# A change to a kernel

A Trainium2 kernel in raw Bass for eight cores. Each change is traced through the code before it is run; then its result is given, and at the end why.

## The inputs

From the reference program:

~~~python
kernel_name = 'mk_conv_seq_d2_conv_nchw512_594d44'
~~~

The reference program's inputs, by name, type and shape, before any split over the cores:

~~~text
x: float32 [8, 512, 32, 32]
L0_conv_w_qkv: float32 [1536, 512]
L0_conv_w_proj: float32 [512, 512]
L0_conv_gamma: float32 [512]
L0_conv_beta: float32 [512]
L1_conv_norm_w: float32 [512]
L1_conv_norm_b: float32 [512]
L1_conv_qkv_w: float32 [1536, 512]
L1_conv_qkv_b: float32 [1536]
L1_conv_proj_w: float32 [512, 512]
L1_conv_proj_b: float32 [512]
~~~

## The kernel

This version passes the check below. Parts that the changes do not touch are left out, as marked.

~~~python
import math
from contextlib import ExitStack
import concourse.bass as bass
import concourse.mybir as mybir
import numpy as np
F32 = mybir.dt.float32
F16 = mybir.dt.float16
ALU = mybir.AluOpType
ACT = mybir.ActivationFunctionType
AX = mybir.AxisListType
CORES = 8
LAYERS = 2
P = 128
HALF = 64
COLS = 512
GROUP = 64
EPS = 1e-5
WEIGHT_SCALE = 16.0
SHIFT_UNIT = 1024.0
HEADROOM = 256.0
SLOTS = 32
QK_FIRST = (3, 1, 1)
OPEN_V_FROM = 2
OPEN_MAX_SLOTS = (0, 4)
B_SLOTS = ((5, 12), (1, 12), (0, 12), (0, 10))
SHIFT_B = (12, 12, 12, 12)
A_SLOTS = ((15, 28), (13, 27), (13, 27))
SHIFT_A = (28, 28, 27)
# ... lines 29 to 35 stand in the diff
OPEN_WEIGHT_MAXIMA = {1: 0, 3: 1, 5: 2, 7: 3}
X_SUM_PAIR = 3
X_SUM_SLOTS = {18: 0, 20: 1, 22: 2, 24: 3}
X_SQUARE_SLOTS = {13: 0, 17: 1, 21: 2, 25: 3}
QKV, PROJ = "qkv", "proj"
# ... lines 41 to 47 left out
def build_program():
    C, N = 512, 1024
    CT = C // P
    PAIRS = CT
    MT = N // P
    NH = N // COLS
    QT = COLS // P
    PW = 3 * P
    ATT = PAIRS * SLOTS
    UNITS = ATT // MT
    RING = 4
    EXP_SCALE = float(HALF) ** -0.5 / WEIGHT_SCALE ** 2
    UNSCALE = 1.0 / WEIGHT_SCALE ** 2
    SHIFT_BONUS = math.log(HEADROOM) / EXP_SCALE / SHIFT_UNIT
    VW, VL = 136, 72
# ... lines 63 to 69 left out
    items = []
    for L in range(LAYERS):
        items += [("v", L, 0, 1)]
        for p in range(PAIRS):
            if p < PAIRS - 1:
                items += [("qk", L, p + 1, k) for k in range(4)]
            else:
                items += [("v", L, p, 1)]
            if p:
# ... lines 79 to 91 stand in the diff
        for part in range(2):
            maxima += [("max", L, 0, 0, nt, mh) for nt in range(part * QT, (part + 1) * QT) for mh in range(2)]
            maxima += [("shift", L, 0, 0, part)]
        for p in range(PAIRS):
# ... lines 96 to 98 left out
    MAX_INDEX = {m: n for n, m in enumerate(maxima)}
    SHIFTS = {m: n for n, m in enumerate(m for m in maxima if m[0] == "shift")}
    def side_slots(p):
        looks = p < PAIRS - 1
        maxes = {t: [] for t in range(SLOTS)}
        first, to = B_SLOTS[p]
# ... lines 105 to 107 left out
        products = {t: [] for t in range(SLOTS)}
        evict = {t: [] for t in range(SLOTS)}
# ... lines 110 to 126 left out
        def deal(its, size, first, last):
            pieces = [(it, k) for it in its for k in range(size)]
            for t, (k0, k1) in spread(len(pieces), first, last).items():
                parts = {}
                for it, k in pieces[k0:k1]:
# ... lines 132 to 144 stand in the diff
        return (it[0], L, *it[1:])
    Q0, Q1, K0, K1 = ("q", 0), ("q", 1), ("k", 0), ("k", 1)
    OPEN_MADE = {it: n for n, it in enumerate([Q0, K0, K1, Q1, "v"])}
    open_acts = [("high", Q0, 0), ("high", K0, 0), ("high", K1, 0), ("high", K0, 1), ("high", K1, 1),
                 ("whole", K0), ("whole", K1), ("high", Q0, 1), ("whole", Q0), ("high", Q1, 0), ("whole", Q1),
# ... lines 150 to 153 left out
    OPEN_REST = {it: n for n, it in enumerate(open_rests)}
    ACTS, LOWS, RESTS = len(open_acts), len(open_lows), len(open_rests)
    WEIGHTS = {(*at, t): (name, k) for at, name, slots in WEIGHT_SETS for k, t in enumerate(slots)}
    in_time = [((QKV, 0, p), k) for p in range(2) for k in range(CT)] + [WEIGHTS[at] for at in sorted(WEIGHTS)]
    W_DONE = {it: n + 1 for n, it in enumerate(in_time)}
    with ExitStack() as ctx:
        def sb(name, shape, dt):
            return ctx.enter_context(nc.sbuf_tensor(name, shape, dt))
        def bank(name):
            return ctx.enter_context(nc.psum_tensor(name, [P, COLS], F32))
        def sem(name):
            return ctx.enter_context(nc.semaphore(name))
# ... lines 166 to 169 left out
        x_f32 = sb("x_f32", [P, CT, N], F32)
        x_hi = sb("x_hi", [P, CT, N], F16)
        x_lo = sb("x_lo", [P, CT, N], F16)
# ... lines 173 to 179 left out
        p_lo = sb("p_lo", [P, 2, MT, COLS], F16)
        h_f32 = xy = p_f32
        assert (RING, 2 * COLS) == (CT, N)
        o_pair = sb("o_pair", [P, MT, P], F32)
        o_hi = sb("o_hi", [P, CT, N], F16)
        o_lo = sb("o_lo", [P, CT, N], F16)
        o_hi_f32, o_lo_f32 = (t[:, :, :].rearrange("p c n -> p (c n)").bitcast(F32) for t in (o_hi, o_lo))
# ... lines 187 to 193 stand in the diff
        params = sb("params", [P, 8 * CT], F32)
        no_bias = sb("no_bias", [P, 1], F32)
        qkv_bias, proj_bias = params[:, 0:3 * CT], params[:, 3 * CT:4 * CT]
        gain = (params[:, 4 * CT:5 * CT], params[:, 6 * CT:7 * CT])
        offset = (params[:, 5 * CT:6 * CT], params[:, 7 * CT:8 * CT])
# ... lines 199 to 207 stand in the diff
        square = [sb(f"square{n}", [P, CT], F32) for n in range(2)]
        var = [sb(f"var{n}", [P, CT], F32) for n in range(2)]
        rstd = [sb(f"rstd{n}", [P, CT], F32) for n in range(2)]
# ... lines 211 to 214 left out
        res_bias = sb("res_bias", [P, CT], F32)
        minus_half = sb("minus_half", [P, CT], F32)
        s_bank = [bank("s_bank0"), bank("s_bank1")]
        m_bank = [bank("m_bank0"), bank("m_bank1")]
        o_bank = [bank("o_bank0"), bank("o_bank1")]
        g_bank = [bank("g_bank0"), bank("g_bank1")]
        open_bank = {Q0: o_bank[0], Q1: o_bank[1], K0: g_bank[0], K1: g_bank[1], "v": s_bank[1]}
        x_loaded = [sem(f"x_loaded{k}") for k in range(CT)]
        w_loaded = [sem(f"w_loaded{k}") for k in range(CT)]
        pair_loaded = [sem(f"pair_loaded{p}") for p in range(1, PAIRS)]
        next_loaded = [sem(f"next_loaded{n}") for n in range(2)]
        proj_loaded, params_loaded = sem("proj_loaded"), sem("params_loaded")
        const_step, const_ready, params_ready = sem("const_step"), sem("const_ready"), sem("params_ready")
# ... lines 228 to 234 stand in the diff
        rows_joined = sem("rows_joined")
        shift_placed = [sem("shift_placed0"), sem("shift_placed1")]
        late_shift_placed = sem("late_shift_placed")
# ... lines 238 to 246 stand in the diff
        rstd_ready = [sem(f"rstd_ready{n}") for n in range(2)]
        norm_ready = sem("norm_ready")
        out_ready, stored = sem("out_ready"), sem("stored")
        block = ctx.enter_context(nc.Block())
        def own(h):
            return slice(h * HALF, (h + 1) * HALF)
        def shift_row(h):
            return HALF if h == 0 else 0
        def half_cols(nh):
            return slice(nh * COLS, (nh + 1) * COLS)
# ... lines 257 to 263 stand in the diff
            return y[:, :, :].rearrange("p a n -> p (a n)")[:, (p - 2) * CT * PW:(p - 1) * CT * PW]\
                .rearrange("p (k n) -> p k n", k=CT)
        def pair_cols(p):
            return slice(p * PW, (p + 1) * PW)
# ... lines 268 to 271 left out
        def bias(L, column, rows=slice(0, P)):
            return qkv_bias[rows, column:column + 1] if L else no_bias[rows, :]
        POOL_RESTS = ATT // 2 - 1
# ... lines 275 to 283 left out
        def _(sp):
# ... lines 285 to 335 left out
            for k in range(CT):
                sp.dma_start(stage(0, 0)[:, k, :], w_qkv[0][k * P:(k + 1) * P, pair_cols(0)]).then_inc(w_loaded[k], 16)
                sp.dma_start(x_f32[:, k, :], x[k * P:(k + 1) * P, :]).then_inc(x_loaded[k], 16)
# ... lines 339 to 341 left out
                    .then_inc(pair_loaded[p - 1], 16)
            load_proj(0, 0)
            open_layer(0)
# ... lines 345 to 352 stand in the diff
        @block.gpsimd
        def _(pool):
            steps = [0]
            def step(ins):
                steps[0] += 1
                ins.then_inc(const_step, 1)
# ... lines 359 to 384 left out
            def open_layer(L):
                for n, it in enumerate(open_rests):
                    what = it if it == "v" else it[0]
                    if n:
                        pool.wait_ge(open_rest, L * RESTS + n)
                    pool.wait_ge(open_act, L * ACTS + max(OPEN_ACT[("whole", what)],
                                                          OPEN_ACT[("high", "v") if it == "v" else ("high", *it)]) + 1)
                    if it == "v":
                        ins = pool.tensor_tensor(v[:, 0, 0:QT, :, VL:VL + HALF],
                                                 open_whole["v"].rearrange("p (m h d) -> p m h d", m=QT, h=2),
                                                 v[:, 0, 0:QT, :, 0:HALF], ALU.subtract)
                    else:
                        (which, nh), h = open_part(what), it[1]
                        upper, lower, rows = ((q_a, q_b, own(h)), (k_a, k_a, own(1 - h)))[which]
                        ins = pool.tensor_tensor(lower[rows, 0, h, half_cols(nh)], open_whole[what][own(h), :],
                                                 upper[own(h), 0, h, half_cols(nh)], ALU.subtract)
                    ins.then_inc(open_rest, 1)
                pool.wait_ge(open_rest, (L + 1) * RESTS)
# ... lines 403 to 420 stand in the diff
            x_rest(2)
            open_layer(1)
            low_parts(1)
        @block.tensor
        def _(pe):
# ... lines 426 to 428 left out
            def v_terms(p, mt):
                rows, terms = slice(mt * P, (mt + 1) * P), []
# ... lines 431 to 434 left out
            def proj_terms(ot, nh, c0, c1):
                cols, terms = half_cols(nh), []
                for c in range(c0, c1):
                    wh, wl = w_hi[:, c, proj_cols(ot)], w_lo[:, c, proj_cols(ot)]
                    terms += [(wh, o_hi[:, c, cols]), (wh, o_lo[:, c, cols]), (wl, o_hi[:, c, cols])]
                return terms
            def claim(item):
                n = INDEX[item]
                if n >= 2:
                    pe.wait_ge(*free(items[n - 2]))
            def products(item, k0=0, k1=None):
                what, L, a, b = item
                g = bank_of(item)
                areas = [g[:, :]]
                if what == "qk":
                    terms = [t for k in range(CT) for t in qkv_terms(a, b // 2, k, half_cols(b % 2))]
# ... lines 451 to 458 stand in the diff
                    claim(item)
                for k in range(k0, k1):
                    last = pe.matmul(areas[k // run], *terms[k], start=(k % run == 0), stop=(k % run == run - 1))
                if k1 == len(terms):
                    last.then_inc(g_made, 1)
            def maximum(item):
                what, L, p, h, *rest = item
                n = MAX_INDEX[item]
                if n >= 2:
                    pe.wait_ge(max_read, n - 1)
                m = m_bank[n % 2]
                if what == "shift":
                    pe.wait_ge(rows_joined, SHIFTS[item] + 1)
# ... lines 472 to 483 stand in the diff
                    last = pe.transpose(g[:, j * P:(j + 1) * P], o_pair[:, half * QT + j, :], ident[:, :])
                last.then_inc(g_made, 1)
            def scores(L, T):
                p, h, nh, mt = T // SLOTS, (T % SLOTS) // (NH * MT), (T // MT) % NH, T % MT
# ... lines 488 to 492 left out
                if G >= 2:
                    pe.wait_ge(p_made, G - 1)
                if T % (NH * MT) == 0:
                    pe.wait_ge(shift_placed[h], 16 * (L * PAIRS + p + 1))
# ... lines 497 to 509 left out
            def weighted_sum(L, u, q):
                p, h, buf = u // 4, (u // 2) % 2, u % 2
                st, o, U = p % 2, o_bank[buf], L * UNITS + u
                if q == 0:
                    pe.wait_ge(p_rest, L * POOL_RESTS + (MT // 2) * (u + 1))
                    if U >= 2:
                        pe.wait_ge(o_read, U - 1)
                    if u == 0:
                        pe.wait_ge(open_rest, L * RESTS + OPEN_REST["v"] + 1)
                    if u % 4 == 0:
                        pe.wait_ge(*free(("v", L, p, 1)))
                c = q * (HALF + 1)
                for mt in range(MT):
                    hi, lo = p_hi[:, buf, mt, q * P:(q + 1) * P], p_lo[:, buf, mt, q * P:(q + 1) * P]
                    pe.matmul(o[:, c:c + HALF + 1], hi, v[:, st, mt, h, 0:HALF + 1], start=(mt == 0), stop=False)
                    pe.matmul(o[:, c:c + HALF], hi, v[:, st, mt, h, VL:VL + HALF], start=False, stop=False)
                    last = pe.matmul(o[:, c:c + HALF + 1], lo, v[:, st, mt, h, 0:HALF + 1], start=False,
                                     stop=(mt == MT - 1))
                if q == QT - 1:
                    last.then_inc(o_made, 1)
            def last_sum(L, mt):
                p, u = PAIRS - 1, UNITS - 1
                st, o, buf, h = p % 2, o_bank[u % 2], u % 2, 1
                if mt == 0:
                    pe.wait_ge(o_read, (L + 1) * UNITS - 2)
                if mt >= MT - 2:
                    pe.wait_ge(p_rest_last, 2 * L + mt - (MT - 2) + 1)
                elif mt % 2 == 0:
                    pe.wait_ge(p_rest, L * POOL_RESTS + (MT // 2) * u + mt // 2 + 1)
                for q in range(QT):
                    c, first, last = q * (HALF + 1), mt == 0 and q == 0, mt == MT - 1 and q == QT - 1
                    hi, lo = p_hi[:, buf, mt, q * P:(q + 1) * P], p_lo[:, buf, mt, q * P:(q + 1) * P]
                    pe.matmul(o[:, c:c + HALF + 1], hi, v[:, st, mt, h, 0:HALF + 1], start=first, stop=False,
                              skip_group_check=True)
                    pe.matmul(o[:, c:c + HALF], hi, v[:, st, mt, h, VL:VL + HALF], start=False, stop=False,
                              skip_group_check=True)
                    ins = pe.matmul(o[:, c:c + HALF + 1], lo, v[:, st, mt, h, 0:HALF + 1], start=False, stop=last,
                                    skip_group_check=True)
                if mt == MT - 1:
                    ins.then_inc(o_made, 1)
            def open_products(L, it, k):
                which, nh = open_part(it)
                terms = qkv_terms(0, which, k, half_cols(nh))
                for n, term in enumerate(terms):
                    last = pe.matmul(open_bank[it][:, :], *term, start=(k == 0 and n == 0),
                                     stop=(k == CT - 1 and n == len(terms) - 1))
                if k == CT - 1:
                    last.then_inc(open_made, 1)
            def open_layer(L):
                for k in range(CT):
                    pe.wait_ge(w_low, W_DONE[(QKV, L, 0), k])
# ... lines 561 to 567 stand in the diff
                if L:
                    pe.wait_ge(p_made, L * ATT)
                terms = [t for j in range(QT) for t in v_terms(0, j)]
                run, done = len(terms) // QT, 0
# ... lines 572 to 594 left out
            def attend(L):
                for p in range(PAIRS):
                    maxes, side, _ = SIDE[p]
                    for t in range(SLOTS):
                        T = p * SLOTS + t
                        scores(L, T)
                        for m in maxes[t]:
# ... lines 602 to 659 stand in the diff
                target, source = weight_parts(name, k, w_hi)
                act.activation(target, source, ACT.Copy, scale=WEIGHT_SCALE).then_inc(w_high, 1)
            def later_weights(name, k):
                if name[0] == PROJ:
# ... lines 664 to 666 left out
                else:
                    act.wait_ge(next_loaded[name[2] % 2], 16 * (name[2] // 2 + 1))
                    act.wait_ge(g_made, INDEX[("v", 0, name[2], 1)] + 1)
                weights_high(name, k)
            def open_layer(L):
                for n, (what, it, *h) in enumerate(open_acts):
# ... lines 673 to 688 left out
                    ins.then_inc(open_act, 1)
                evict(("v", L, 0, 1))
            def evict(item):
                what, L, a, b = item
                act.wait_ge(g_made, INDEX[item] + 1)
                g, cols = bank_of(item), half_cols(b % 2)
                if what == "qk":
                    which, st = b // 2, a % 2
                    for h in range(2):
                        last = act.activation((q_a, k_a)[which][own(h), st, h, cols], g[own(h), :], ACT.Identity,
                                              bias=bias(L, which * CT + a, own(h)))
                    last.then_inc(g_high, 1)
                elif what == "v":
                    act.activation(v[:, a % 2, 4 * b:4 * b + 4, :, 0:HALF],
# ... lines 703 to 713 stand in the diff
                act.wait_ge(s_made, G + 1)
                if T % MT == 0 and U >= 2:
                    act.wait_ge(o_made, U - 1)
                if T % 2 == 0 and j >= RING:
                    act.wait_ge(p_rest, L * POOL_RESTS + j - RING + 1)
                act.activation(p_f32[:, j % RING, half_cols(T % 2)], s[:, :], ACT.Exp, scale=EXP_SCALE)
                act.activation(p_hi[:, u % 2, T % MT, :], s[:, :], ACT.Exp, scale=EXP_SCALE).then_inc(p_made, 1)
            def squares_of_x(k):
                act.activation(y[:, k, :], x_f32[:, k, :], ACT.Square, accum_out=x_sums[:, 1, k:k + 1])\
                    .then_inc(x_squared, 1)
            def attend(L):
                for p in range(PAIRS):
                    evictions = SIDE[p][2]
                    for t in range(SLOTS):
                        for it in evictions[t]:
                            evict(of_layer(L, it))
                        if (L, p, t) in WEIGHTS:
# ... lines 731 to 748 stand in the diff
                act.activation(x_hi[:, k, :], x_f32[:, k, :], ACT.Identity, scale=norm_a[1][:, k:k + 1],
                               bias=norm_b[1][:, k:k + 1]).then_inc(x_high, 1)
            for k in range(CT):
                act.wait_ge(w_loaded[k], 16)
                weights_high((QKV, 0, 0), k)
                act.wait_ge(x_loaded[k], 16)
                act.activation(x_hi[:, k, :], x_f32[:, k, :], ACT.Copy).then_inc(x_high, 1)
            act.wait_ge(const_ready, 1)
# ... lines 757 to 769 stand in the diff
            open_layer(1)
            attend(1)
            close(1)
        @block.vector
        def _(dve):
            def weights_low(name, k):
                high, source = weight_parts(name, k, w_hi)
                target, _ = weight_parts(name, k, w_lo)
                dve.wait_ge(w_high, W_DONE[name, k])
                dve.scalar_tensor_tensor(out=target, in0=source, scalar=WEIGHT_SCALE, in1=high, op0=ALU.mult,
                                         op1=ALU.subtract).then_inc(w_low, 1)
            def qk_low(L, p, which, nh, h, source):
                upper, lower, rows = ((q_a, q_b, own(h)), (k_a, k_a, own(1 - h)))[which]
                c, cols = which * CT + p, half_cols(nh)
# ... lines 784 to 786 left out
            def v_low(p, half, source):
                return dve.tensor_tensor(v[:, p % 2, 4 * half:4 * half + 4, :, VL:VL + HALF],
                                         source[:, :].rearrange("p (m h d) -> p m h d", m=4, h=2),
                                         v[:, p % 2, 4 * half:4 * half + 4, :, 0:HALF], ALU.subtract)
# ... lines 791 to 801 stand in the diff
                        last = qk_low(L, a, b // 2, b % 2, h, g)
                elif what == "v":
                    last = v_low(a, b, g)
                else:
                    last = dve.scalar_tensor_tensor(out=o_lo[:, a, cols], in0=g[:, :], scalar=bias(L, 2 * CT + a),
                                                    in1=o_hi[:, a, cols], op0=ALU.add, op1=ALU.subtract)
                last.then_inc(g_free, 1)
# ... lines 809 to 827 left out
            def divide(L, u):
                h, nh, U, p = (u // 2) % 2, u % 2, L * UNITS + u, u // 4
                dve.wait_ge(o_made, U + 1)
                if u % 4 == 0 and U:
                    dve.wait_ge(g_made, INDEX[("turn", L, p - 1, 1) if p else ("turn", L - 1, PAIRS - 1, 1)] + 1)
                o = o_bank[u % 2][:, 0:QT * (HALF + 1)].rearrange("p (q d) -> p q d", d=HALF + 1)
                dve.reciprocal(recip[:, u % 2, :], o[:, :, HALF]).then_inc(o_recip, 1)
                dve.wait_ge(o_recip, U + 1)
                dve.tensor_tensor(o_pair[:, nh * QT:(nh + 1) * QT, own(h)], o[:, :, 0:HALF],
                                  recip[:, u % 2, :].unsqueeze(2).to_broadcast([P, QT, HALF]), ALU.mult)\
                    .then_inc(o_read, 1)
# ... lines 839 to 851 left out
            def attend(L):
                for p in range(PAIRS):
                    maxes_at, _, evictions = SIDE[p]
                    for t in range(SLOTS):
                        T = p * SLOTS + t
                        if T == OPEN_MAX_SLOTS[1]:
                            join_rows(("shift", L, 0, 0, 1))
                        if t == SHIFT_B[p]:
                            join_rows(("shift", L, p, 1, 0))
                        if p < PAIRS - 1 and t == SHIFT_A[p]:
                            join_rows(("shift", L, p + 1, 0, 0))
                        for m in maxes_at[t]:
# ... lines 864 to 869 stand in the diff
                            k = X_SUM_SLOTS[t]
                            dve.tensor_reduce(x_sums[:, 0, k:k + 1], x_f32[:, k, :], AX.X, ALU.add).then_inc(x_summed, 1)
                        if (L, p, t - 1) in WEIGHTS:
                            weights_low(*WEIGHTS[L, p, t - 1])
            def last_rest(L, T):
                u, j = T // MT, T // 2
# ... lines 876 to 912 stand in the diff
                link(dve.tensor_copy(mean[n][:, :, :], means))
# ... lines 914 to 939 stand in the diff
                link(dve.scalar_tensor_tensor(out=total, in0=off, scalar=float(N), in1=sv, op0=ALU.mult, op1=ALU.add),
                     dve.tensor_tensor(sq, sq, a, ALU.mult),
                     dve.tensor_tensor(res_bias[:, :], off, proj_bias[:, :], ALU.add))
                link(dve.tensor_tensor(cr, total, sv, ALU.add),
                     dve.tensor_tensor(sq, sq, x_sums[:, 1, :], ALU.add))
                link(dve.tensor_tensor(cr, cr, off, ALU.mult))
                dve.tensor_tensor(sums1[:, 1, :], sq, cr, ALU.add).then_inc(sums_ready, 1)
            def residual(ot):
                dve.scalar_tensor_tensor(out=x_f32[:, ot, :], in0=y[:, ot, :], scalar=norm_a[0][:, ot:ot + 1],
                                         in1=x_f32[:, ot, :], op0=ALU.mult, op1=ALU.add).then_inc(x1_made, 1)
# ... lines 950 to 957 left out
            def normalise(ot):
                dve.wait_ge(x1_made, ot + 1)
                dve.tensor_scalar(h_f32[:, ot, :], x_f32[:, ot, :], norm_a[1][:, ot:ot + 1], norm_b[1][:, ot:ot + 1],
                                  ALU.mult, ALU.add).then_inc(h_made, 1)
            def x_rest(k):
                dve.wait_ge(h_made, k + 1)
                dve.wait_ge(x_high, CT + k + 1)
                dve.tensor_tensor(x_lo[:, k, :], h_f32[:, k, :], x_hi[:, k, :], ALU.subtract).then_inc(x_low, 1)
            for k in range(CT):
                weights_low((QKV, 0, 0), k)
                dve.wait_ge(x_high, k + 1)
                dve.tensor_tensor(x_lo[:, k, :], x_f32[:, k, :], x_hi[:, k, :], ALU.subtract).then_inc(x_low, 1)
            dve.wait_ge(const_ready, 1)
            dve.wait_ge(params_loaded, 16)
            dve.tensor_scalar(qkv_bias, qkv_bias, WEIGHT_SCALE, None, ALU.mult).then_inc(params_ready, 1)
# ... lines 973 to 982 stand in the diff
            residual(1)
            factors1()
# ... lines 985 to 990 left out
            normalise(3)
            x_rest(CT - 1)
# ... lines 993 to 1001 stand in the diff
    from concourse.bass_utils import run_bass_kernel_spmd
    x = np.asarray(x)
# ... lines 1004 to 1021 left out
~~~

## The check

Each version is built for the chip and then run in the instruction-level simulator with its race detector on. The run must end, and the outputs must be finite and agree with the reference within bounds. A version can fail by a data race, a semaphore race, a deadlock, NaN or inf, wrong values, a read of memory that it has not written, or a refusal by the build. The simulator fills memory that was never written with NaN and refuses most reads of bytes that still belong to an earlier tile.

## Change 1, to the kernel above

~~~diff
--- before.py
+++ after.py
@@ -29,7 +29,18 @@
 TURN_SLOTS = (None, (14, 16), (13, 15), (10, 11))
 V_SLOTS = ((16, 25), (16, 30), (18, 30))
 LAST_V_SLOTS = (0, 5)
-PART_SLOTS = (13, 28)
+HELD = ((0, 1), (1, 1), (0, 0))
+HELD_SLOTS = (14, 28)
+LATE_SUM_SLOTS = {26: (0,), 27: (1,), 28: (2, 3)}
+LATE_DIVIDE_SLOT, LATE_TURN_SLOT = 29, 30
+PROJ_ORDER = ((0, 0), (1, 0), (3, 0), (2, 0), (0, 1), (1, 1), (2, 1), (3, 1))
+ACT_READS = (("y", 0, 0), ("square", 0, 0), ("y", 1, 0), ("square", 1, 0), ("turn", 1), ("y", 3, 0), ("square", 3, 0),
+             ("y", 2, 0), ("square", 2, 0), ("y", 0, 1), ("y", 1, 1), ("square", 0, 1), ("y", 2, 1), ("square", 1, 1),
+             ("y", 3, 1))
+DVE_READS = (("cross", 0, 0), ("cross", 1, 0), ("turn", 1), ("cross", 3, 0), ("cross", 2, 0), ("cross", 0, 1),
+             ("cross", 1, 1), ("cross", 2, 1), ("square", 2, 1), ("cross", 3, 1), ("square", 3, 1))
+X1_BIAS_PAIR = 1
+X1_BIAS_SLOTS = {11: 0, 13: 1, 15: 2, 17: 3}
 SUM_SLOTS = {2: 0, 3: 1, 5: 2, 7: 3}
 LAST_SUM_SLOTS = {29: (0,), 30: (1,), 31: (2, 3)}
 OPEN_WEIGHT_ACTS = {8: 0, 9: 1, 10: 2, 12: 3}
@@ -79,13 +90,11 @@
                 items += [("turn", L, p - 1, half) for half in range(NH)]
             if p < PAIRS - 1:
                 items += [("v", L, p + 1, half) for half in range(2 if p < PAIRS - 2 else 1)]
-            if p == PAIRS - 1:
-                items += [("part", L, ot, nh) for ot in range(CT) for nh in range(NH)]
         items += [("turn", L, PAIRS - 1, half) for half in range(NH)]
-        items += [("final", L, ot, nh) for ot in range(CT) for nh in range(NH)]
     INDEX = {item: n for n, item in enumerate(items)}
-    DVE_FREES = {item: n for n, item in enumerate(i for i in items if i[0] != "part")}
-    ACT_FREES = {item: n for n, item in enumerate(i for i in items if i[0] == "part")}
+    PROJ_INDEX = {it: n for n, it in enumerate(PROJ_ORDER)}
+    ACT_READ = {it: n + 1 for n, it in enumerate(i for i in ACT_READS if i[0] != "turn")}
+    DVE_READ = {it: n + 1 for n, it in enumerate(i for i in DVE_READS if i[0] != "turn")}
     HIGHS = {item: n for n, item in enumerate(i for i in items if i[0] in ("qk", "v", "turn"))}
     maxima = []
     for L in range(LAYERS):
@@ -132,13 +141,14 @@
                     parts.setdefault(it, []).append(k)
                 for it, ks in parts.items():
                     products[t].append((it, ks[0], ks[-1] + 1))
-                    if ks[-1] + 1 == size:
+                    if ks[-1] + 1 == size and it[0] != "held":
                         evict[t + 1].append(it)
         if p < PAIRS - 1:
             deal([("v", p + 1, half) for half in range(2 if p < PAIRS - 2 else 1)], 4 * 3 * CT, *V_SLOTS[p])
         if p == PAIRS - 1:
             deal([("v", p, 1)], 4 * 3 * CT, *LAST_V_SLOTS)
-            deal([("part", ot, nh) for ot in range(CT) for nh in range(NH)], 3 * (CT - 1), *PART_SLOTS)
+            for n, (ot, nh) in enumerate(HELD):
+                deal([("held", ot, nh)], 3 * (CT - 1), HELD_SLOTS[0] + 5 * n, HELD_SLOTS[0] + 5 * n + 4)
         return maxes, products, evict
     SIDE = [side_slots(p) for p in range(PAIRS)]
     def of_layer(L, it):
@@ -187,7 +197,6 @@
         open_whole = {it: o_hi_f32[:, n * COLS:(n + 1) * COLS] for n, it in enumerate((Q0, Q1, K0, K1))}
         open_whole["v"] = o_lo_f32[:, 0:COLS]
         y = sb("y", [P, CT, N], F32)
-        squares = p_lo[:, :, :, :].rearrange("p b (t c) n -> p (b t) (c n)", c=N // COLS)
         rows_ident = sb("rows_ident", [P, MT + P], F32)
         row_max, ident, full_rows = rows_ident[:, 0:MT], rows_ident[:, MT:MT + P], rows_ident[:, 0:P]
         group_mean = sb("group_mean", [P, P], F32)
@@ -199,9 +208,10 @@
         maxes = sb("maxes", [P, 2, 2, MT], F32)
         shift_rows = sb("shift_rows", [MT, 3, P], F16)
         recip = sb("recip", [P, 2, QT], F32)
-        sums0 = sb("sums0", [P, 3, CT], F32)
+        sums0 = sb("sums0", [P, NH, 2, CT], F32)
         sums1 = sb("sums1", [P, 2, CT], F32)
         x_sums = sb("x_sums", [P, 2, CT], F32)
+        xy_sums = sb("xy_sums", [P, NH, CT], F32)
         xy_sum = sb("xy_sum", [P, CT], F32)
         y_sum, plain, plain_sq, cross = (sb(name, [P, CT], F32) for name in ("y_sum", "plain", "plain_sq", "cross"))
         mean = [sb(f"mean{n}", [P, 2, CT], F32) for n in range(2)]
@@ -228,7 +238,8 @@
         w_high, w_low, x_high, x_low = sem("w_high"), sem("w_low"), sem("x_high"), sem("x_low")
         x_low_pool = sem("x_low_pool")
         open_made, open_act, open_low, open_rest = sem("open_made"), sem("open_act"), sem("open_low"), sem("open_rest")
-        g_made, g_high, g_free, g_free_act = sem("g_made"), sem("g_high"), sem("g_free"), sem("g_free_act")
+        g_made, g_high, g_free = sem("g_made"), sem("g_high"), sem("g_free")
+        proj_made, act_read, dve_read = sem("proj_made"), sem("act_read"), sem("dve_read")
         q_copied = [sem(f"q_copied{h}") for h in range(2)]
         k_copied = [sem(f"k_copied{h}") for h in range(2)]
         max_made, max_read = sem("max_made"), sem("max_read")
@@ -238,9 +249,8 @@
         s_made, p_made, p_rest, p_rest_last = sem("s_made"), sem("p_made"), sem("p_rest"), sem("p_rest_last")
         o_made, o_recip, o_read = sem("o_made"), sem("o_recip"), sem("o_read")
         links = sem("links")
-        y_made, x1_made, h_made = sem("y_made"), sem("x1_made"), sem("h_made")
-        squared, x_squared, x_summed = sem("squared"), sem("x_squared"), sem("x_summed")
-        xy_made, xy_summed, xy_own = sem("xy_made"), sem("xy_summed"), sem("xy_own")
+        x1_made, h_made, x1_biased = sem("x1_made"), sem("h_made"), sem("x1_biased")
+        x_squared, x_summed = sem("x_squared"), sem("x_summed")
         sums_ready = sem("sums_ready")
         mean_made = [sem(f"mean_made{n}") for n in range(2)]
         var_ready = [sem(f"var_ready{n}") for n in range(2)]
@@ -257,7 +267,12 @@
         def bank_of(item):
             return g_bank[INDEX[item] % 2]
         def free(item):
-            return (g_free_act, ACT_FREES[item] + 1) if item[0] == "part" else (g_free, DVE_FREES[item] + 1)
+            return g_free, INDEX[item] + 1
+        def proj_bank(ot, nh):
+            first = INDEX[("turn", 0, PAIRS - 1, 1)] % 2
+            if nh:
+                return (m_bank + s_bank)[ot]
+            return g_bank[first] if ot % 2 == 0 else g_bank[1 - first]
         def stage(L, p):
             if L or p < 2:
                 return w_in[:, p % 2, :, :]
@@ -345,8 +360,7 @@
             attend(0)
             open_layer(1)
             attend(1)
-            for n in range(CT * NH):
-                ot, nh = n // NH, n % NH
+            for n, (ot, nh) in enumerate(PROJ_ORDER):
                 sp.wait_ge(out_ready, n + 1)
                 sp.dma_start(out[ot * P:(ot + 1) * P, half_cols(nh)], y[:, ot, half_cols(nh)]).then_inc(stored, 16)
             sp.wait_ge(stored, 16 * CT * NH)
@@ -403,18 +417,12 @@
             def root(n):
                 pool.wait_ge(var_ready[n], 1)
                 pool.tensor_tensor(rstd[n][:, :], var[n][:, :], minus_half[:, :], ALU.pow).then_inc(rstd_ready[n], 1)
-            def x_times_y(ot):
-                pool.wait_ge(y_made, NH * (ot + 1))
-                pool.tensor_tensor(xy[:, ot, :], x_f32[:, ot, :], y[:, ot, :], ALU.mult).then_inc(xy_made, 1)
             def x_rest(k):
                 pool.wait_ge(h_made, k + 1)
                 pool.wait_ge(x_high, CT + k + 1)
                 pool.tensor_tensor(x_lo[:, k, :], h_f32[:, k, :], x_hi[:, k, :], ALU.subtract).then_inc(x_low_pool, 1)
             open_layer(0)
             low_parts(0)
-            pool.wait_ge(p_rest, POOL_RESTS)
-            for ot in range(CT - 1):
-                x_times_y(ot)
             for n in range(2):
                 root(n)
             x_rest(1)
@@ -451,8 +459,6 @@
                 elif what == "v":
                     terms = [t for j in range(4) for t in v_terms(a, 4 * b + j)]
                     areas = [g[:, j * P:(j + 1) * P] for j in range(4)]
-                else:
-                    terms = proj_terms(a, b, *((0, CT - 1) if what == "part" else (CT - 1, CT)))
                 run = len(terms) // len(areas)
                 k1 = len(terms) if k1 is None else k1
                 if k0 == 0:
@@ -472,12 +478,26 @@
                     pe.transpose(m[:, 0:P], full_rows, ident).then_inc(max_made, 1)
                 else:
                     nt, mh = rest
-                    rows = slice(0, P) if p else own(h)
+                    rows = slice(0, P) if p or h else own(h)
                     pe.matmul(m[:, :], q_a[rows, p % 2, h, nt * P:(nt + 1) * P], k_a[rows, p % 2, h, half_cols(mh)],
                               start=True, stop=True).then_inc(max_made, 1)
+            def project(L, ot, nh, k0, k1):
+                o, terms = proj_bank(ot, nh), proj_terms(ot, nh, 0, CT)
+                for k in range(k0, k1):
+                    last = pe.matmul(o[:, :], *terms[k], start=(k == 0), stop=(k == len(terms) - 1))
+                if k1 == len(terms):
+                    last.then_inc(proj_made, 1)
+            def proj_read(L, ot, nh):
+                if L:
+                    pe.wait_ge(out_ready, PROJ_INDEX[ot, nh] + 1)
+                else:
+                    pe.wait_ge(act_read, ACT_READ["square", ot, nh])
+                    pe.wait_ge(dve_read, DVE_READ["cross", ot, nh])
             def turn(L, p, half):
                 item = ("turn", L, p, half)
                 claim(item)
+                if p == PAIRS - 1 and half == 1:
+                    proj_read(L, 0, 0)
                 pe.wait_ge(o_read, L * UNITS + 4 * p + 3 + half)
                 g = bank_of(item)
                 for j in range(QT):
@@ -561,7 +581,7 @@
                     pe.wait_ge(*x_split(L, k))
                     if k == 0 and L:
                         pe.wait_ge(o_read, L * UNITS)
-                        pe.wait_ge(*free(("final", L - 1, CT - 1, NH - 1)))
+                        pe.wait_ge(*free(("turn", L - 1, PAIRS - 1, 1)))
                     for it in (Q0, K0, K1):
                         open_products(L, it, k)
                 pe.wait_ge(open_act, L * ACTS + OPEN_ACT[("high", K1, 0)] + 1)
@@ -602,58 +622,79 @@
                             if m == ("max", p + 1, 0, 0, 0):
                                 pe.wait_ge(q_copied[0], 16 * (L * PAIRS + p + 2))
                                 pe.wait_ge(*free(("qk", L, p + 1, 2)))
+                            if m == ("max", 0, 1, 0, 0):
+                                pe.wait_ge(open_rest, L * RESTS + OPEN_REST[(K1, 1)] + 1)
+                                pe.wait_ge(q_copied[1], 16 * (L * PAIRS + 1))
                             if m == ("max", p + 1, 0, 0, 1):
                                 pe.wait_ge(*free(("qk", L, p + 1, 3)))
                             maximum(of_layer(L, m))
                         if p and t in TURN_SLOTS[p]:
                             turn(L, p - 1, TURN_SLOTS[p].index(t))
+                        if p == PAIRS - 1 and t == LATE_TURN_SLOT:
+                            turn(L, p, 0)
                         for it, k0, k1 in side[t]:
                             if it == ("qk", 1, 0) and k0 == 0 and L == 0:
                                 pe.wait_ge(const_ready, 2)
                             if it[0] == "qk" and it[2] == 0 and k0 == 0:
                                 pe.wait_ge(w_low, W_DONE[(QKV, L, it[1]), CT - 1])
-                            if it == ("part", 0, 0) and k0 == 0:
-                                pe.wait_ge(w_low, W_DONE[(PROJ, L), CT - 1])
-                                pe.wait_ge(*free(("turn", L, PAIRS - 2, 1)))
+                            if it[0] == "held":
+                                if it[1:] == HELD[0] and k0 == 0:
+                                    pe.wait_ge(w_low, W_DONE[(PROJ, L), CT - 1])
+                                    pe.wait_ge(*free(("turn", L, PAIRS - 2, 1)))
+                                    pe.wait_ge(max_read, MAX_INDEX[("shift", L, PAIRS - 1, 1, 0)] + 1)
+                                project(L, it[1], it[2], k0, k1)
+                                continue
                             products(of_layer(L, it), k0, k1)
-                        if T % MT in SUM_SLOTS and T >= MT:
+                        if T % MT in SUM_SLOTS and MT <= T < ATT - MT:
                             weighted_sum(L, T // MT - 1, SUM_SLOTS[T % MT])
+                        if p == PAIRS - 1:
+                            for q in LATE_SUM_SLOTS.get(t, ()):
+                                weighted_sum(L, UNITS - 2, q)
                         if p == PAIRS - 1:
                             for mt in LAST_SUM_SLOTS.get(t, ()):
                                 last_sum(L, mt)
             def close(L):
-                turn(L, PAIRS - 1, 0)
-                for mt in range(1 + max(LAST_SUM_SLOTS[SLOTS - 1]), MT):
+                part, whole = 3 * (CT - 1), 3 * CT
+                for mt in range(1 + max(LAST_SUM_SLOTS[SLOTS - 1]), MT - 2):
                     last_sum(L, mt)
+                pe.wait_ge(p_made, (L + 1) * ATT - 1)
+                project(L, 2, 1, 0, part)
+                for mt in range(MT - 2, MT):
+                    last_sum(L, mt)
+                pe.wait_ge(*free(("turn", L, PAIRS - 1, 0)))
+                project(L, 0, 0, part, whole)
+                project(L, 1, 0, 0, whole)
                 turn(L, PAIRS - 1, 1)
-            def final(L, ot):
-                for nh in range(NH):
-                    if ot == 0:
-                        pe.wait_ge(*free(("turn", L, PAIRS - 1, nh)))
-                    products(("final", L, ot, nh))
+                pe.wait_ge(p_made, (L + 1) * ATT)
+                project(L, 3, 1, 0, part)
+                proj_read(L, 1, 0)
+                project(L, 3, 0, 0, whole)
+                pe.wait_ge(*free(("turn", L, PAIRS - 1, 1)))
+                project(L, 2, 0, 0, whole)
+                for ot in range(CT):
+                    project(L, ot, 1, part, whole)
             def group_means(n):
                 if n == 0:
-                    pe.wait_ge(squared, CT)
+                    pe.wait_ge(act_read, len(ACT_READ))
+                    pe.wait_ge(dve_read, len(DVE_READ))
                 else:
                     pe.wait_ge(sums_ready, 1)
                 means = m_bank[n][:, 0:2 * CT].rearrange("p (s c) -> p s c", s=2)
-                ins = pe.matmul(means, group_mean[:, :], (sums0, sums1)[n][:, 0:2, :], start=True, stop=bool(n))
                 if n == 0:
-                    ins = pe.matmul(means[:, 0, :], group_mean[:, :], sums0[:, 2, :], start=False, stop=True)
+                    for nh in range(NH):
+                        ins = pe.matmul(means, group_mean[:, :], sums0[:, nh, :, :], start=(nh == 0), stop=(nh == NH - 1))
+                else:
+                    ins = pe.matmul(means, group_mean[:, :], sums1[:, :, :], start=True, stop=True)
                 ins.then_inc(mean_made[n], 1)
             open_layer(0)
             attend(0)
             close(0)
-            for ot in range(CT):
-                final(0, ot)
             pe.wait_ge(max_read, MAX_INDEX[("max", 1, 0, 0, 0, 0)])
             for n in range(2):
                 group_means(n)
             open_layer(1)
             attend(1)
             close(1)
-            for ot in range(CT):
-                final(1, ot)
         @block.scalar
         def _(act):
             def weights_high(name, k):
@@ -703,11 +744,6 @@
                                    g[:, :].rearrange("p (m h d) -> p m h d", m=4, h=2), ACT.Copy).then_inc(g_high, 1)
                 elif what == "turn":
                     act.activation(o_hi[:, a, cols], g[:, :], ACT.Identity, bias=bias(L, 2 * CT + a)).then_inc(g_high, 1)
-                else:
-                    if L == 0:
-                        act.wait_ge(x_squared, a + 1)
-                    act.activation(y[:, a, cols], g[:, :], ACT.Identity, scale=UNSCALE,
-                                   bias=res_bias[:, a:a + 1] if L else no_bias[:, :]).then_inc(g_free_act, 1)
             def exps(L, T):
                 u, j, G = T // MT, T // 2, L * ATT + T
                 U, s = L * UNITS + u, s_bank[T % 2]
@@ -731,18 +767,32 @@
                             later_weights(*WEIGHTS[L, p, t])
                         if L == 0 and p == X_SUM_PAIR and t in X_SQUARE_SLOTS:
                             squares_of_x(X_SQUARE_SLOTS[t])
+                        if L and p == X1_BIAS_PAIR and t in X1_BIAS_SLOTS:
+                            add_bias(X1_BIAS_SLOTS[t])
                         exps(L, p * SLOTS + t)
+            def add_bias(k):
+                act.activation(x_f32[:, k, :], x_f32[:, k, :], ACT.Identity, bias=res_bias[:, k:k + 1])\
+                    .then_inc(x1_biased, 1)
+            def copy_y(ot, nh):
+                act.wait_ge(proj_made, PROJ_INDEX[ot, nh] + 1)
+                act.wait_ge(x_squared, ot + 1)
+                act.activation(y[:, ot, half_cols(nh)], proj_bank(ot, nh)[:, :], ACT.Identity, scale=UNSCALE,
+                               bias=no_bias[:, :], accum_out=sums0[:, nh, 0, ot:ot + 1]).then_inc(act_read, 1)
+            def square_y(ot, nh):
+                act.activation(x_lo[:, ot, half_cols(nh)], proj_bank(ot, nh)[:, :], ACT.Square, scale=UNSCALE,
+                               accum_out=sums0[:, nh, 1, ot:ot + 1]).then_inc(act_read, 1)
             def close(L):
                 evict(("turn", L, PAIRS - 1, 0))
-                evict(("turn", L, PAIRS - 1, 1))
-            def squares_of_y(ot):
-                act.wait_ge(y_made, NH * (ot + 1))
-                act.activation(squares[:, ot, :], y[:, ot, :], ACT.Square, accum_out=sums0[:, 1, ot:ot + 1])\
-                    .then_inc(squared, 1)
-            def sum_of_xy(ot):
-                act.wait_ge(xy_made, ot + 1)
-                act.activation(squares[:, CT + ot, :], xy[:, ot, :], ACT.Copy, accum_out=xy_sum[:, ot:ot + 1])\
-                    .then_inc(xy_summed, 1)
+                if L:
+                    evict(("turn", L, PAIRS - 1, 1))
+                    return
+                for what, ot, *nh in ACT_READS:
+                    if what == "turn":
+                        evict(("turn", L, PAIRS - 1, 1))
+                    elif what == "y":
+                        copy_y(ot, *nh)
+                    else:
+                        square_y(ot, *nh)
             def x_round(k):
                 act.wait_ge(norm_ready, 1)
                 act.wait_ge(x1_made, k + 1)
@@ -757,13 +807,6 @@
             open_layer(0)
             attend(0)
             close(0)
-            squares_of_y(0)
-            squares_of_y(1)
-            sum_of_xy(0)
-            squares_of_y(2)
-            squares_of_y(3)
-            sum_of_xy(1)
-            sum_of_xy(2)
             for k in range(CT):
                 x_round(k)
             act.wait_ge(params_ready, 1)
@@ -791,11 +834,6 @@
             def evict(item):
                 what, L, a, b = item
                 g, cols = bank_of(item), half_cols(b % 2)
-                if what == "part":
-                    if L:
-                        dve.wait_ge(g_free_act, ACT_FREES[item] + 1)
-                        dve.tensor_tensor(y[:, a, cols], y[:, a, cols], x_f32[:, a, cols], ALU.add).then_inc(y_made, 1)
-                    return
                 dve.wait_ge(g_high, HIGHS[item] + 1)
                 if what == "qk":
                     for h in range(2):
@@ -864,6 +902,8 @@
                             read_maximum(of_layer(L, m))
                         if T % MT == 0 and T >= 2 * MT:
                             divide(L, T // MT - 2)
+                        if p == PAIRS - 1 and t == LATE_DIVIDE_SLOT:
+                            divide(L, UNITS - 2)
                         for it in evictions[t]:
                             evict(of_layer(L, it))
                         if L == 0 and p == X_SUM_PAIR and t in X_SUM_SLOTS:
@@ -876,37 +916,50 @@
                 dve.wait_ge(p_made, L * ATT + T + 1)
                 dve.tensor_tensor(p_lo[:, u % 2, T % MT, :], p_f32[:, j % RING, half_cols(T % 2)],
                                   p_hi[:, u % 2, T % MT, :], ALU.subtract).then_inc(p_rest_last, 1)
+            def square_of_y(ot, nh):
+                dve.wait_ge(act_read, ACT_READ["y", ot, nh])
+                cols = half_cols(nh)
+                dve.scalar_tensor_tensor(out=x_hi[:, ot, cols], in0=proj_bank(ot, nh)[:, :], scalar=UNSCALE,
+                                         in1=y[:, ot, cols], op0=ALU.mult, op1=ALU.mult,
+                                         accum_out=sums0[:, nh, 1, ot:ot + 1])
+                dve.engine_nop().then_inc(dve_read, 1)
+            def x_times_y(ot, nh):
+                dve.wait_ge(proj_made, PROJ_INDEX[ot, nh] + 1)
+                cols = half_cols(nh)
+                dve.scalar_tensor_tensor(out=x_hi[:, ot, cols], in0=proj_bank(ot, nh)[:, :], scalar=UNSCALE,
+                                         in1=x_f32[:, ot, cols], op0=ALU.mult, op1=ALU.mult,
+                                         accum_out=xy_sums[:, nh, ot:ot + 1])
+                dve.engine_nop().then_inc(dve_read, 1)
+            def finish(ot, nh):
+                dve.wait_ge(proj_made, CT * NH + PROJ_INDEX[ot, nh] + 1)
+                dve.wait_ge(x1_biased, ot + 1)
+                cols = half_cols(nh)
+                dve.scalar_tensor_tensor(out=y[:, ot, cols], in0=proj_bank(ot, nh)[:, :], scalar=UNSCALE,
+                                         in1=x_f32[:, ot, cols], op0=ALU.mult, op1=ALU.add).then_inc(out_ready, 1)
             def close(L):
                 last_rest(L, ATT - 2)
-                divide(L, UNITS - 2)
                 last_rest(L, ATT - 1)
+                evict(("turn", L, PAIRS - 1, 0))
                 divide(L, UNITS - 1)
-                evict(("turn", L, PAIRS - 1, 0))
-                evict(("turn", L, PAIRS - 1, 1))
+                if L:
+                    for n, (ot, nh) in enumerate(PROJ_ORDER):
+                        if n == 2:
+                            evict(("turn", L, PAIRS - 1, 1))
+                        finish(ot, nh)
+                    return
+                for what, ot, *nh in DVE_READS:
+                    if what == "turn":
+                        evict(("turn", L, PAIRS - 1, 1))
+                    elif what == "cross":
+                        x_times_y(ot, *nh)
+                    else:
+                        square_of_y(ot, *nh)
             chain = [0]
             def link(*steps):
                 for ins in steps:
                     ins.then_inc(links, 1)
                 chain[0] += len(steps)
                 dve.wait_ge(links, chain[0])
-            def final(L, ot, nh):
-                item, cols = ("final", L, ot, nh), half_cols(nh)
-                dve.wait_ge(g_made, INDEX[item] + 1)
-                if nh == 0:
-                    dve.wait_ge(g_free_act, ACT_FREES[("part", L, ot, 1)] + 1)
-                    if L:
-                        dve.wait_ge(y_made, CT * NH + NH * (ot + 1))
-                if L == 0:
-                    ins = dve.scalar_tensor_tensor(out=y[:, ot, cols], in0=bank_of(item)[:, :], scalar=UNSCALE,
-                                                   in1=y[:, ot, cols], op0=ALU.mult, op1=ALU.add,
-                                                   accum_out=sums0[:, 2 * nh, ot:ot + 1])
-                    ins.then_inc(g_free, 1)
-                    dve.engine_nop().then_inc(y_made, 1)
-                else:
-                    ins = dve.scalar_tensor_tensor(out=y[:, ot, cols], in0=bank_of(item)[:, :], scalar=UNSCALE,
-                                                   in1=y[:, ot, cols], op0=ALU.mult, op1=ALU.add)
-                    ins.then_inc(out_ready, 1)
-                    dve.engine_nop().then_inc(g_free, 1)
             def variance(n):
                 dve.wait_ge(mean_made[n], 1)
                 means = m_bank[n][:, 0:2 * CT].rearrange("p (s c) -> p s c", s=2)
@@ -914,26 +967,22 @@
                 link(dve.tensor_tensor(square[n][:, :], mean[n][:, 0, :], mean[n][:, 0, :], ALU.mult))
                 dve.scalar_tensor_tensor(out=var[n][:, :], in0=mean[n][:, 1, :], scalar=EPS, in1=square[n][:, :],
                                          op0=ALU.add, op1=ALU.subtract).then_inc(var_ready[n], 1)
-            def sum_of_xy(ot):
-                dve.wait_ge(y_made, NH * (ot + 1))
-                dve.scalar_tensor_tensor(out=squares[:, CT + ot, :], in0=y[:, ot, :], scalar=1.0, in1=x_f32[:, ot, :],
-                                         op0=ALU.mult, op1=ALU.mult, accum_out=xy_sum[:, ot:ot + 1])
-                dve.engine_nop().then_inc(xy_own, 1)
             def factors0():
                 a, off, t = norm_a[0][:, :], norm_b[0][:, :], tmp[0][:, :]
                 ys, sv, sq, cr = y_sum[:, :], plain[:, :], plain_sq[:, :], cross[:, :]
                 total = sums1[:, 0, :]
                 dve.wait_ge(x_squared, CT)
                 dve.wait_ge(x_summed, CT)
-                dve.wait_ge(xy_summed, CT - 1)
-                dve.wait_ge(xy_own, 1)
-                dve.wait_ge(y_made, NH * CT)
+                dve.wait_ge(act_read, len(ACT_READ))
+                dve.wait_ge(dve_read, len(DVE_READ))
+                link(dve.tensor_tensor(ys, sums0[:, 0, 0, :], sums0[:, 1, 0, :], ALU.add),
+                     dve.tensor_tensor(sq, sums0[:, 0, 1, :], sums0[:, 1, 1, :], ALU.add),
+                     dve.tensor_tensor(xy_sum[:, :], xy_sums[:, 0, :], xy_sums[:, 1, :], ALU.add))
                 dve.wait_ge(rstd_ready[0], 1)
-                link(dve.tensor_tensor(a, rstd[0][:, :], gain[0][:, :], ALU.mult),
-                     dve.tensor_tensor(ys, sums0[:, 0, :], sums0[:, 2, :], ALU.add))
+                link(dve.tensor_tensor(a, rstd[0][:, :], gain[0][:, :], ALU.mult))
                 link(dve.tensor_tensor(t, mean[0][:, 0, :], a, ALU.mult),
                      dve.tensor_tensor(sv, ys, a, ALU.mult),
-                     dve.tensor_tensor(sq, sums0[:, 1, :], a, ALU.mult))
+                     dve.tensor_tensor(sq, sq, a, ALU.mult))
                 link(dve.tensor_tensor(off, offset[0][:, :], t, ALU.subtract),
                      dve.tensor_tensor(sv, sv, x_sums[:, 0, :], ALU.add),
                      dve.scalar_tensor_tensor(out=sq, in0=xy_sum[:, :], scalar=2.0, in1=sq, op0=ALU.mult, op1=ALU.add))
@@ -973,10 +1022,7 @@
             open_layer(0)
             attend(0)
             close(0)
-            for n in range(NH * CT):
-                final(0, n // NH, n % NH)
             variance(0)
-            sum_of_xy(CT - 1)
             factors0()
             residual(0)
             variance(1)
@@ -993,9 +1039,6 @@
             open_layer(1)
             attend(1)
             close(1)
-            for ot in range(CT):
-                for nh in range(NH):
-                    final(1, ot, nh)
     return nc
 def kernel(x, L0_conv_w_qkv, L0_conv_w_proj, L0_conv_gamma, L0_conv_beta, L1_conv_norm_w, L1_conv_norm_b,
            L1_conv_qkv_w, L1_conv_qkv_b, L1_conv_proj_w, L1_conv_proj_b):
~~~

### Trace

1. Hunks in order.
   - Constants: HELD, LATE_* slots, PROJ_ORDER, ACT_READS and DVE_READS replace PART_SLOTS.
   - `items` loses "part" and "final"; ACT_READ and DVE_READ are added.
   - `deal` deals "held" pieces. `squares` goes; `sums0` becomes [P,2,2,4] and `xy_sums` is new.
   - Semaphores `proj_made`, `act_read`, `dve_read` and `x1_biased` replace several. `free` is simplified, and `proj_bank` spreads the projections over the g, m and s banks.
   - SP stores in PROJ_ORDER. Pool loses `x_times_y`.
   - PE: full rows for maxima of pair 0 head 1; `project`, `proj_read`, a late turn, a new `close` and `group_means`.
   - ACT: `copy_y`, `square_y`, `add_bias`. DVE: `x_times_y`, `square_of_y`, `finish`, `factors0`.

2. Counts. ACT_READS has 15 entries, one of them a turn, so ACT_READ has 14 and ACT increments `act_read` 14 times. DVE_READS has 11 with one turn, so 10 increments. `group_means` and `factors0` wait for `len(ACT_READ)` and `len(DVE_READ)`, the dicts: 14 and 10. Squares are 00, 10, 30, 20, 01, 11 on ACT plus 21, 31 on DVE, so every `sums0[:, nh, 1, ot]` is written. All eight sums of y and all eight crosses are written too. These close.

3. Order of `proj_made`. PE finishes 00, 10, 30, 20, then `for ot in range(CT): project(L, ot, 1, part, whole)`, that is 01, 11, 21, 31. This equals PROJ_ORDER, so each `PROJ_INDEX + 1` names the right projection, and in layer 1 `CT * NH +` adds the 8 from layer 0.

4. Late slots of pair 3. `weighted_sum(14)` runs at slots 26 to 28 and waits for `p_rest` 60 and `o_read` 13; exps for unit 14 end at T=119 (slot 23). DVE divides unit 14 at slot 29; PE turns half 0 at slot 30, waiting for `o_read` 15. Does DVE's new `close` order block PE? `last_rest` 126 and 127 come first, then the eviction of turn 0 (PE issued it at slot 30, ACT evicts it first in `close`), then `divide(15)`. PE needs turn 0 freed only after `last_sum(7)`. No cycle appears here.

5. Scratch. `square_y` writes x_lo and DVE writes x_hi while x is still layer 0's. Both wait on `proj_made`, after the last v and qk products on PE. `x_round` and `x_rest` come after `factors0`, which waits for 14 and 10. `add_bias` rewrites x_f32 in layer 1 pair 1, after `x1_made`; `finish` waits for `x1_biased`. Across engines these writes are ordered.

6. Full-row maxima. `("max", 0, 1, 0, 0)` waits for the rest of K1 head 1 and for `q_copied[1]` at 16·(4L+1), which supplies both halves of the rows. The order inside `open_rests` is left out, so whether (K0,1) precedes cannot be read.

7. Both ACT's `copy_y(0,0)` and DVE's `x_times_y(0,0)` wait only for `proj_made` 1 and then read g_bank[first]. Is anything between them? No line orders the two. The Trainium skill's PSUM page says that two engines on one bank and quadrant collide, reads against reads included. On the chip this is a hazard on its own; whether the simulator reports two reads is not shown.

8. Banks in layer 0. `proj_bank` takes `first = INDEX[("turn", 0, PAIRS - 1, 1)] % 2`. Items per layer: 1 v; pair 0 has 4+2=6; pair 1 has 4+2+2=8; pair 2 has 4+2+1=7; pair 3 has 1+2=3; the last turns 2. The sum is 27. In layer 0 the turn (3,1) is item 26, so first = 0; turn (3,0) is item 25, g_bank[1]. Projections (0,0) and (2,0) lie in g_bank[0], and (1,0) and (3,0) in g_bank[1]. Held (0,0) sits in bank 0 from slot 24 while turn (3,0) uses bank 1. `project(1,0)` follows `free(turn 3,0)`. Turn (3,1) goes to bank 0 after `proj_read(L, 0, 0)`. Layer 0 is consistent.

9. Does layer 1 keep that parity? 27 is odd, so turn (1,3,0) is item 52 and turn (1,3,1) is item 53. `bank_of` gives g_bank[0] and g_bank[1]. `proj_bank` still uses the layer 0 index and does not take L, so (0,0) stays in g_bank[0] and (1,0) in g_bank[1]. The roles are swapped.

10. First effect in layer 1. Held (0,0) puts nine terms in g_bank[0] at slots 24 to 28. At slot 30 `turn(1,3,0)` claims item 50 (long freed) and transposes into all 512 columns of g_bank[0]. The partial sum is gone. Later `project(L, 0, 0, part, whole)` continues with start=False on what the turn left there. Output block (0,0) is then wrong.

11. Second effect. PE runs `project(L, 1, 0, 0, whole)` into g_bank[1], then `turn(L, 3, 1)`, which is item 53 and also g_bank[1]. Its waits are the claim on item 51, `proj_read(L, 0, 0)` = `out_ready` 1, and `o_read` 32. DVE issues `finish(0,0)`, which gives `out_ready` 1, then `finish(1,0)`, which reads g_bank[1] and gives 2. Nothing makes the transposes wait for 2; `proj_read(L, 1, 0)` stands after the turn. So PE writes a bank that DVE reads, with no order between them. `o_read` 32 comes from `divide(15)`, before either `finish`, so it does not help.

12. Could the claim or the freeing of turn 0 close it? `free(turn 3,0)` concerns DVE's earlier eviction, and the claim on item 51 concerns pair 2. Neither follows `finish(1,0)`. The next use is also skewed: `project(3,0)` enters g_bank[1] after `out_ready` 2, with no wait there for turn (3,1), whose `free` wait stands one line later. ACT and DVE can still be reading that turn. A second unordered pair therefore exists.

13. Weighing. The overwritten sum in step 10 would make wrong values at the end, if the run got there, while the unordered PE write against DVE reads of g_bank[1] is there on every schedule and, if both are reached, would be met by the race detector during the run, before any comparison. Step 7's pair in layer 0 belongs to the same class, if reads are reported. A check on the interrupted accumulation group is possible but not shown. The forecast is a data race in PSUM, with wrong values as the next candidate.

Verdict before the run: it fails with a data race (chance of passing: 5 in 100).

### Result

The version failed with a data race.

~~~text
PsumBankConflict: PSUM bank conflict (core 0): Activation READ(g_bank0) and the earlier DVE READ(g_bank0) both use PSUM bank 6, partitions 0-31, and nothing orders them: the earlier instruction is DVE instruction #263 and engine Activation is only synchronized with DVE instructions through #260.
Prior Instruction I-8408 : DVE TensorScalarPtr out=[dt.float16@x_hi_set:[[4096, 128], [1, 512]], dt.float32@xy_sums_set:[[8, 128], [1, 1]]] in=[dt.float32@g_bank0_set:[[512, 128], [1, 512]], 0.00390625, dt.float32@x_f32_set:[[4096, 128], [1, 512]]] op0=AluOpType.mult reverse0=False op1=AluOpType.mult reverse1=False apply_transpose=False is_tensor_scalar_addr=False is_scalar_tensor_tensor=True is_tensor_tensor_scan=False negate_second_output=False 
Current Instruction I-7272 : ACT Activation out=[dt.float32@y_set:[[4096, 128], [1, 512]], dt.float32@sums0_set:[[16, 128], [1, 1]]] in=[dt.float32@g_bank0_set:[[512, 128], [1, 512]], dt.float32@no_bias_set:[[1, 128], [1, 1]], 0.00390625, 0] func=ActivationFunctionType.Identity  update:S[act_read]++1
~~~

## Trying a fix

Step 7 found it: ACT's I-7272 is `copy_y(0, 0)`, DVE's I-8408 (#263) is `x_times_y(0, 0)`, both reading `g_bank0`, bank 6, while ACT knows DVE only through #260. Steps 9 to 12 name a second fault, `proj_bank` ignoring `L`, mended too.

~~~diff
--- before.py
+++ after.py
@@ -269,6 +269,6 @@
         def free(item):
             return g_free, INDEX[item] + 1
-        def proj_bank(ot, nh):
-            first = INDEX[("turn", 0, PAIRS - 1, 1)] % 2
+        def proj_bank(L, ot, nh):
+            first = INDEX[("turn", L, PAIRS - 1, 1)] % 2
             if nh:
                 return (m_bank + s_bank)[ot]
@@ -483,5 +483,5 @@
                               start=True, stop=True).then_inc(max_made, 1)
             def project(L, ot, nh, k0, k1):
-                o, terms = proj_bank(ot, nh), proj_terms(ot, nh, 0, CT)
+                o, terms = proj_bank(L, ot, nh), proj_terms(ot, nh, 0, CT)
                 for k in range(k0, k1):
                     last = pe.matmul(o[:, :], *terms[k], start=(k == 0), stop=(k == len(terms) - 1))
@@ -777,8 +777,8 @@
                 act.wait_ge(proj_made, PROJ_INDEX[ot, nh] + 1)
                 act.wait_ge(x_squared, ot + 1)
-                act.activation(y[:, ot, half_cols(nh)], proj_bank(ot, nh)[:, :], ACT.Identity, scale=UNSCALE,
+                act.activation(y[:, ot, half_cols(nh)], proj_bank(0, ot, nh)[:, :], ACT.Identity, scale=UNSCALE,
                                bias=no_bias[:, :], accum_out=sums0[:, nh, 0, ot:ot + 1]).then_inc(act_read, 1)
             def square_y(ot, nh):
-                act.activation(x_lo[:, ot, half_cols(nh)], proj_bank(ot, nh)[:, :], ACT.Square, scale=UNSCALE,
+                act.activation(x_lo[:, ot, half_cols(nh)], proj_bank(0, ot, nh)[:, :], ACT.Square, scale=UNSCALE,
                                accum_out=sums0[:, nh, 1, ot:ot + 1]).then_inc(act_read, 1)
             def close(L):
@@ -919,6 +919,7 @@
             def square_of_y(ot, nh):
                 dve.wait_ge(act_read, ACT_READ["y", ot, nh])
+                dve.wait_ge(dve_read, DVE_READ["cross", ot, nh])
                 cols = half_cols(nh)
-                dve.scalar_tensor_tensor(out=x_hi[:, ot, cols], in0=proj_bank(ot, nh)[:, :], scalar=UNSCALE,
+                dve.scalar_tensor_tensor(out=x_hi[:, ot, cols], in0=proj_bank(0, ot, nh)[:, :], scalar=UNSCALE,
                                          in1=y[:, ot, cols], op0=ALU.mult, op1=ALU.mult,
                                          accum_out=sums0[:, nh, 1, ot:ot + 1])
@@ -926,6 +927,7 @@
             def x_times_y(ot, nh):
                 dve.wait_ge(proj_made, PROJ_INDEX[ot, nh] + 1)
+                dve.wait_ge(act_read, ACT_READ.get(("square", ot, nh), ACT_READ["y", ot, nh]))
                 cols = half_cols(nh)
-                dve.scalar_tensor_tensor(out=x_hi[:, ot, cols], in0=proj_bank(ot, nh)[:, :], scalar=UNSCALE,
+                dve.scalar_tensor_tensor(out=x_hi[:, ot, cols], in0=proj_bank(0, ot, nh)[:, :], scalar=UNSCALE,
                                          in1=x_f32[:, ot, cols], op0=ALU.mult, op1=ALU.mult,
                                          accum_out=xy_sums[:, nh, ot:ot + 1])
@@ -935,5 +937,5 @@
                 dve.wait_ge(x1_biased, ot + 1)
                 cols = half_cols(nh)
-                dve.scalar_tensor_tensor(out=y[:, ot, cols], in0=proj_bank(ot, nh)[:, :], scalar=UNSCALE,
+                dve.scalar_tensor_tensor(out=y[:, ot, cols], in0=proj_bank(L, ot, nh)[:, :], scalar=UNSCALE,
                                          in1=x_f32[:, ot, cols], op0=ALU.mult, op1=ALU.add).then_inc(out_ready, 1)
             def close(L):
~~~

Each DVE cross now follows ACT's last read of that bank, and ACT waits for DVE only through PE and only for earlier reads, so no cycle closes. In layer 1 the turn at item 53 and block (0,0) share g_bank[1], as the waits expect. The two squares on DVE also wait for the cross that wrote the same scratch in x_hi. No count changes. Left-out lines, the full-row maxima above all, remain the risk. Chance of passing: 79 in 100.

The patched version passed the check.

In the patched version ACT's reads of each layer 0 projection precede DVE's, and `proj_bank` follows the layer's parity. The passing run met neither fault; the second was read from the code and had not been reported by a run. The patched version was not run on a chip. It cures the reported fault by ordering ACT's and DVE's reads of one projection's bank, whose overlap cannot be kept. It puts ACT's reads first; the rule asks only for some order between the two. The added `dve_read` wait in `square_of_y` was not tested alone, so its need is not proven.

## Why change 1 failed

The rule that decides is in the Trainium skill's PSUM page: two engines on one bank and quadrant conflict, reads against reads included. `copy_y`'s other wait, for `x_squared`, is on a count that ACT itself raises, so it orders nothing against DVE.

Before the change the sums had no second reader in PSUM: DVE's `final` waited for `g_free_act`, raised by ACT's read of the part, and the squares and products were taken from y in SBUF.

The second fault has its own rule: a bank chosen by an item's index must be recomputed per layer when a layer has an odd number of items, here 27.

A chip would be harmed if the reads overlap: the page measures an error status and mostly wrong data for the ScalarE and VectorE read pair.

The trace in hindsight. The forecast was right about the class, but by a different pair: step 13 chose the layer 1 transposes against `finish(1,0)`, while the run stopped at step 7's pair.

Step 7 found the cause, though its "wait only" passes over `copy_y`'s wait for `x_squared`, which changes nothing between ACT and DVE. It left open "whether the simulator reports two reads is not shown"; the message settles that it does. Step 13's "the unordered PE write against DVE reads of g_bank[1]" was not the first met.

The layer 1 parity faults of steps 9 to 12 recount correctly: 27 items per layer, turns 52 and 53, banks 0 and 1. No run showed them, since the first stopped in layer 0 and the patched version takes `INDEX[("turn", L, PAIRS - 1, 1)]`.

Step 6 leaves the order inside `open_rests` open, as it rests on left-out lines. The patched version keeps the full-row maxima and passes.

To carry over. When a change lets two engines access the same PSUM bank and quadrant, check that something orders the two accesses, directly or through another engine, even if both are reads; an order from the producer to each reader is not enough. When a bank map is fixed from layer 0's index, recompute the parity for every later layer.
